# A change to a kernel

A Trainium2 kernel in raw Bass. Each change is traced through the code before it is run; then its result is given, and at the end why.

## The inputs

From the reference program:

~~~python
kernel_name = 'mk_xattn_seq_d2_seqx_r4_15ef7e'
~~~

The reference program's inputs, by name, type and shape:

~~~text
x: float32 [2, 512, 512]
ctx_2048: float32 [2, 1024, 512]
mask_Bx1xSxS2_ff0: float32 [2, 1, 512, 1024]
L0_xattn_Wq: float32 [512, 512]
L0_xattn_bq: float32 [512]
L0_xattn_Wk: float32 [512, 128]
L0_xattn_bk: float32 [128]
L0_xattn_Wv: float32 [512, 128]
L0_xattn_bv: float32 [128]
L0_xattn_Wo: float32 [512, 512]
L0_xattn_bo: float32 [512]
L0_xattn_gamma: float32 [512]
L0_xattn_beta: float32 [512]
L1_xattn_ln1_scale: float32 [512]
L1_xattn_ln1_offset: float32 [512]
L1_xattn_wq1: float32 [512, 2048]
L1_xattn_bq1: float32 [2048]
L1_xattn_wk1: float32 [512, 2048]
L1_xattn_bk1: float32 [2048]
L1_xattn_wv1: float32 [512, 2048]
L1_xattn_bv1: float32 [2048]
L1_xattn_wo1: float32 [2048, 512]
L1_xattn_bo1: float32 [512]
L1_xattn_bias_k1: float32 [1, 1, 16, 128]
L1_xattn_bias_v1: float32 [1, 1, 16, 128]
L1_xattn_ln2_scale: float32 [512]
L1_xattn_ln2_offset: float32 [512]
L1_xattn_wq2: float32 [512, 2048]
L1_xattn_bq2: float32 [2048]
L1_xattn_wk2: float32 [512, 2048]
L1_xattn_bk2: float32 [2048]
L1_xattn_wv2: float32 [512, 2048]
L1_xattn_bv2: float32 [2048]
L1_xattn_wo2: float32 [2048, 512]
L1_xattn_bo2: float32 [512]
L1_xattn_bias_k2: float32 [1, 1, 16, 128]
L1_xattn_bias_v2: float32 [1, 1, 16, 128]
L1_xattn_ln_mlp_scale: float32 [512]
L1_xattn_ln_mlp_offset: float32 [512]
L1_xattn_w_fc1: float32 [512, 2048]
L1_xattn_b_fc1: float32 [2048]
L1_xattn_w_fc2: float32 [2048, 512]
L1_xattn_b_fc2: float32 [512]
~~~

## The kernel

This version passes the check below. Parts that the changes do not touch are left out, as marked.

~~~python
from contextlib import ExitStack
import numpy as np
import concourse.bass as bass
from concourse import mybir
F32 = mybir.dt.float32
F32R = mybir.dt.float32r
BF16 = mybir.dt.bfloat16
F16 = mybir.dt.float16
ALU = mybir.AluOpType
ACT = mybir.ActivationFunctionType
AX = mybir.AxisListType
P = 128
B, L, S, D = 2, 512, 1024, 512
# ... lines 14 to 16 left out
LAYERS, HEADS, KD = 2, 16, 128
PAIRS = HEADS // 2
F = 2048
FPAIRS = F // 256
# ... lines 21 to 24 left out
Q_ORDER = (0, 0, 1, 1, 0, 2)
K_ORDER = (0, 1, 0, 1, 2, 0)
STACK = HD * len(Q_ORDER)
VW = 64
STEPS0 = LT * GROUPS
# ... lines 30 to 41 stand in the diff
U_B = U_END[-1] + 12 + U_MLP
F_Q0, F_K0, F_Q1, F_K1, F_V = 0, (1, 2), 3, (4, 5), (6, 7, 8, 9)
FS_K0, FS_K1, FS_V, FS_Q0, FS_Q1 = (0, 1), (2, 3), (4, 5, 6, 9), 7, 8
F_PAIR = 10
QK_B = 2 + LAYERS * PAIRS + FPAIRS // 2
V_B = LAYERS * PAIRS
# ... lines 48 to 51 left out
def build(nc, d):
    with ExitStack() as ctx:
        sems = {}
        def sem(name):
            sems[name] = ctx.enter_context(nc.semaphore(name))
            return sems[name]
        start = (nc.sbuf_base + 31) // 32 * 32
        at = [start]
# ... lines 60 to 74 left out
        ident = sb("ident", [P, P], F32)
# ... lines 76 to 83 left out
        region = at[0]
# ... lines 85 to 93 left out
        at[0] = loop0
# ... lines 95 to 97 left out
        at[0] = inputs_at = end0
# ... lines 99 to 105 left out
        ends = [at[0]]
        at[0] = parts_at
        parts = sb("parts", [P, 3, 512], BF16, 2)
        at[0] = inputs_at
# ... lines 110 to 113 left out
        at[0] = region
# ... lines 115 to 117 left out
        projected_at = at[0]
# ... lines 119 to 122 left out
        turned_at = at[0]
# ... lines 124 to 126 left out
        pextb = sb("pextb", [P, 256], F32, 2)
# ... lines 128 to 131 left out
        nm = sb("nm", [P, STEPS], F32)
        pext = sb("pext", [P, STEPS], F32)
        sums = sb("sums", [P, STEPS], F32)
        z = sb("z", [P, STEPS], F32)
        r = sb("r", [P, STEPS], F32)
        ends.append(at[0])
# ... lines 138 to 144 stand in the diff
        assert at[0] <= turned_at
        assert max(ends) <= nc.sbuf_usable_end, (max(ends), nc.sbuf_usable_end)
        ps_s = [ctx.enter_context(nc.psum_tensor(f"ps_s{i}", [P, S], F32)) for i in range(2)]
        ps_t = [ctx.enter_context(nc.psum_tensor(f"ps_t{i}", [P, 512], F32)) for i in range(2)]
        ps_m = [ctx.enter_context(nc.psum_tensor(f"ps_m{i}", [P, 512], F32)) for i in range(2)]
        scr_k = nc.dram_tensor("scr_k", [2, P, 3, 512], BF16, kind="Internal").ap()
        scr_q = nc.dram_tensor("scr_q", [4, P, 3, 512], BF16, kind="Internal").ap()
        const_in = sem("const_in")
        xres_in, kv_in, ctx_in, x_in = sem("xres_in"), sem("kv_in"), sem("ctx_in"), sem("x_in")
        mask_in, row_in, rows0_in = sem("mask_in"), sem("row_in"), sem("rows0_in")
        qk_in, v_in, o_in, bv_in = sem("qk_in"), sem("v_in"), sem("o_in"), sem("bv_in")
        scr_out, stack_in = sem("scr_out"), sem("stack_in")
        out_done = sem("out_done")
        const_made = sem("const_made")
        in_hi, in_lo, kv_lo = sem("in_hi"), sem("in_lo"), sem("kv_lo")
        qk_hi, qk_lo = sem("qk_hi"), sem("qk_lo")
        v_hi, v_lo = sem("v_hi"), sem("v_lo")
        o_hi, o_lo = sem("o_hi"), sem("o_lo")
        bank_filled = sem("bank_filled")
        bank_free = sem("bank_free")
        part_done = sem("part_done")
        v3_done = sem("v3_done")
        s0_filled, raw0_done, max0_done, exp0_done = sem("s0_filled"), sem("raw0_done"), sem("max0_done"), sem("exp0_done")
        t0_filled, t0_hi, t0_lo = sem("t0_filled"), sem("t0_hi"), sem("t0_lo")
        pv0_done, pv0_free = sem("pv0_done"), sem("pv0_free")
        a0_done = sem("a0_done")
        row_added = sem("row_added")
        var_done, sqrt_done, ln_done = sem("var_done"), sem("sqrt_done"), sem("ln_done")
        turn_filled, h_done, h_hi, h_lo = sem("turn_filled"), sem("h_done"), sem("h_hi"), sem("h_lo")
        col_done = sem("col_done")
        proj_hi, proj_lo = sem("proj_hi"), sem("proj_lo")
        s_filled, raw_done, nm_done, exp_done = sem("s_filled"), sem("raw_done"), sem("nm_done"), sem("exp_done")
        t_filled, t_hi, t_lo = sem("t_filled"), sem("t_hi"), sem("t_lo")
        px_copied, c_hi, c_lo = sem("px_copied"), sem("c_hi"), sem("c_lo")
        den_done = sem("den_done")
        g_hi, g_lo, mlp_out = sem("g_hi"), sem("g_lo"), sem("mlp_out")
        out_ready, batch_done = sem("out_ready"), sem("batch_done")
        apart_sp, apart_pe, apart_dve = sem("apart_sp"), sem("apart_pe"), sem("apart_dve")
        dve_step = sem("dve_step")
        block = ctx.enter_context(nc.Block())
        def f32(t):
            return t.bitcast(F32)
        def k_half(h, i):
            return [x[:, i * 512:(i + 1) * 512] for x in kT[h]]
        def q_all(h):
            return [x[:] for x in qT[h]]
        def v_tiles(i):
            return [x[:, 2 * i:2 * i + 2, :] for x in v]
# ... lines 193 to 195 left out
        def _(sp):
# ... lines 197 to 207 left out
            def load_v(use, src):
                sp.wait_ge(v_lo, use + 1)
# ... lines 210 to 213 left out
            def load_bv(k, f):
                sp.wait_ge(proj_lo, 2 + F_PAIR * k)
                sp.dma_start(bv_row[:], d["bv"][f, :].partition_broadcast(P)).then_inc(bv_in, 16)
# ... lines 217 to 278 left out
        def _(pool):
# ... lines 280 to 290 left out
            def lo_qk(use, slot):
                pool.wait_ge(qk_hi, 2 * use + slot + 1)
                flat = [w[:, slot].rearrange("p c n -> p (c n)") for w in wa]
                lo(flat[1], stg_qk[:, slot, :], flat[0]).then_inc(qk_lo, 1)
            def lo_v(use):
                pool.wait_ge(v_hi, use + 1)
                flat = [w[:, 2].rearrange("p c n -> p (c n)") for w in wa]
                lo(flat[1], stg_v[:], flat[0]).then_inc(v_lo, 1)
# ... lines 299 to 314 left out
            with pool.Fori(0, B) as b:
# ... lines 316 to 321 left out
                for y in range(LAYERS):
                    def lo_proj(k, dst):
                        pool.wait_ge(proj_hi, F0 + k + 1)
                        x = proj[k % 2][:]
                        if len(dst[1].shape) == 3:
                            x = x.rearrange("p (s n) -> p s n", s=2)
                        lo(dst[1], x, dst[0]).then_inc(proj_lo, 1)
                    def lo_c(j):
                        pool.wait_ge(c_hi, 4 * it + j + 1)
                        h, off = j // 2, (j % 2) * 256
                        lo(cT[1][:, h, off:off + 256], cf[j % 2][:], cT[0][:, h, off:off + 256]).then_inc(c_lo, 1)
                    f0 = y * PAIRS
                    it = b * V_B + f0
                    F0 = it * F_PAIR
                    if y == 0:
                        lo_qk(b * QK_B + 2, 0)
                        lo_qk(b * QK_B + 2, 1)
                        lo_v(it)
                        for i in range(2):
# ... lines 341 to 348 stand in the diff
                    lo_proj(FS_Q1, q_all(1))
                    lo_proj(FS_V[3], v_tiles(3))
                    pool.wait_ge(ln_done, (b * 3 + y + 1) * LT)
                    add_row(b * TURNS + 1 + y)
                    lo_qk(b * QK_B + 3 + f0, 0)
                    lo_qk(b * QK_B + 3 + f0, 1)
                    with pool.Fori(0, PAIRS - 1) as pr:
                        it = b * V_B + f0 + pr
                        f = f0 + pr
                        F0 = (it + 1) * F_PAIR
                        lo_c(0)
# ... lines 360 to 379 stand in the diff
                    lo_c(0)
                    if more:
                        lo_proj(FS_K0[0], k_half(0, 0))
                    lo_o(b * O_B + f0 + PAIRS - 1)
                    if more:
# ... lines 385 to 396 stand in the diff
                lo_o(b * O_B + V_B)
                for j in range(FPAIRS // 2):
                    more = j < FPAIRS // 2 - 1
                    if more:
                        lo_qk(b * QK_B + 3 + V_B + j, 0)
                    lo_o(b * O_B + V_B + 2 * j + 1)
# ... lines 403 to 406 left out
        def _(act):
            def copy(out, in_):
                return nc.scalar.activation(out, in_, ACT.Copy)
            def split_w0(use, w):
                act.wait_ge(qk_in, 16 * (use + 1))
                copy(w[0][:].rearrange("p (s c) n -> p s (c n)", s=2), stg_qk[:]).then_inc(qk_hi, 2)
            def split_qk(use, slot):
                act.wait_ge(qk_in, 16 * (use + 1))
                copy(wa[0][:, slot].rearrange("p c n -> p (c n)"), stg_qk[:, slot, :]).then_inc(qk_hi, 1)
            def split_v(use):
                act.wait_ge(v_in, 16 * (use + 1))
                copy(wa[0][:, 2].rearrange("p c n -> p (c n)"), stg_v[:]).then_inc(v_hi, 1)
            def split_o(use):
                act.wait_ge(o_in, 16 * (use + 1))
                copy(wo[0][:], stg_o[:]).then_inc(o_hi, 1)
# ... lines 422 to 424 left out
            def turn_hi(k):
                for i, c in enumerate(TURN_ORDER):
                    act.wait_ge(h_done, CT * k + i + 1)
                    copy(hT[0][:, c, :], h_fea[:, c, :]).then_inc(h_hi, 1)
            with act.Fori(0, B) as b:
                act.wait_ge(kv_in, 16 * (b + 1))
                copy(w0kv[0][:], st_kv[:]).then_inc(in_hi, 1)
                act.wait_ge(ctx_in, 16 * (b + 1))
                for c in range(CT):
                    copy(ctxT[0][:, c, :], st_ctx[:, c, :]).then_inc(in_hi, 1)
                act.wait_ge(x_in, 16 * (b + 1))
                copy(hT[0][:], st_x[:]).then_inc(in_hi, 1)
# ... lines 437 to 462 left out
                for i, c in enumerate(TURN_ORDER):
                    act.wait_ge(turn_filled, CT * (b * TURNS) + i + 1)
                    copy(hT[0][:, c, :], turned_bank(c)).then_inc(h_hi, 1)
                for y in range(LAYERS):
                    def hi_proj(n, k, dst):
                        act.wait_ge(bank_free, n0 + n + 3)
                        x = proj[k % 2][:]
                        if len(dst[0].shape) == 3:
                            x = x.rearrange("p (s n) -> p s n", s=2)
                        copy(dst[0], x).then_inc(proj_hi, 1)
# ... lines 473 to 478 left out
                                             scale=SCALE1, accum_out=sums[:, i:i + 1]).then_inc(exp_done, 1)
                    def turned(t):
                        off = (t % 2) * P
                        for q in range(2):
# ... lines 483 to 491 stand in the diff
                    f0 = y * PAIRS
                    it = b * V_B + f0
                    T = it * STEPS
                    n0 = b * U_B + (U_PROJ0 if y == 0 else U_END[y - 1])
                    start, vs = (T_START, T_V) if y == 0 else (L_START, L_V)
                    if y == 0:
                        split_qk(b * QK_B + 2, 0)
                        split_qk(b * QK_B + 2, 1)
                        split_v(it)
                        root(b * TURNS)
                        for i in range(2):
                            hi_proj(T_K0[i], FS_K0[i], k_half(0, i))
                        for i in range(2):
# ... lines 505 to 511 stand in the diff
                    exp(0)
                    hi_proj(start + S_Q1, FS_Q1, q_all(1))
                    hi_proj(start + S_V3, FS_V[3], v_tiles(3))
                    exp(1)
# ... lines 516 to 520 left out
                    split_qk(b * QK_B + 3 + f0, 1)
                    with act.Fori(0, PAIRS - 1) as pr:
                        it = b * V_B + f0 + pr
                        f = f0 + pr
                        T = it * STEPS
# ... lines 526 to 551 stand in the diff
                    more = y + 1 < LAYERS
                    pvs = L_PV if more else E_PV
                    for t in range(2, STEPS):
                        turned(t)
# ... lines 556 to 561 stand in the diff
                        if t == 2:
# ... lines 563 to 573 stand in the diff
                def gelu(fp):
                    act.wait_ge(g_lo, (b * FPAIRS + fp) * 2 + 2)
                    for i in range(2):
                        act.wait_ge(bank_filled, b * U_B + U_B - U_MLP + 2 * fp + i + 1)
                        nc.scalar.activation(g[i][:], ps_m[i][:], ACT.Gelu,
                                             bias=colf[:, fp * 2 + i:fp * 2 + i + 1]).then_inc(bank_free, 1)
                    for i in range(2):
                        act.wait_ge(bank_free, b * U_B + U_B - U_MLP + 2 * fp + i + 3)
                        copy(gT[fp % 2][i][0][:], g[i][:]).then_inc(g_hi, 1)
                gelu(0)
                for j in range(FPAIRS // 2):
                    more = j < FPAIRS // 2 - 1
# ... lines 586 to 596 left out
        def _(pe):
            def passes(out, lhs, rhs, n_tiles, start=True, stop=True):
                for c in range(n_tiles):
                    for i, (x, y) in enumerate(PASSES):
                        mm = nc.tensor.matmul(out, lhs(x, c), rhs(y, c), start=start and c == 0 and i == 0,
# ... lines 602 to 605 left out
            def turn(k, src, ready=None):
                for lt in range(LT):
                    if ready is not None:
                        pe.wait_ge(ln_done, ready + lt + 1)
                    for c in TURN_ORDER:
                        mm = nc.tensor.transpose(turned_bank(c)[:, lt * P:(lt + 1) * P],
                                                 src[:, lt, c * P:(c + 1) * P], ident[:])
                        if lt == LT - 1:
                            mm.then_inc(turn_filled, 1)
# ... lines 615 to 618 left out
            with pe.Fori(0, B) as b:
# ... lines 620 to 626 left out
                for i in range(4):
                    free(nb + 2 + i)
                    for s in range(2):
                        st = 2 * i + s
                        mm = passes(ps_m[i % 2][:, s * 256:(s + 1) * 256],
# ... lines 632 to 695 left out
                n0 = nb + U_PROJ0
# ... lines 697 to 700 left out
                for lt in range(LT):
                    free(n0 + T_OUT + lt)
                    passes(ps_m[(T_OUT + lt) % 2][:], lambda x, c: hT[x][:, c, lt * P:(lt + 1) * P],
                           lambda y, c: w0o[y][:, c, :], CT).then_inc(bank_filled, 1)
                for y in range(LAYERS):
                    def project(n, slot, h, src, tokens):
                        free(n0 + n)
                        passes(ps_m[n % 2][:], lambda x, c: wa[x][:, slot, c, h * P:(h + 1) * P],
                               lambda q, c: src[q][:, c, tokens], CT).then_inc(bank_filled, 1)
                    def project_k(n, h, i):
                        project(n, 1, h, ctxT, slice(i * 512, (i + 1) * 512))
                    def project_q(n, h):
                        project(n, 0, h, hT, slice(0, L))
                    def project_v(n, i):
                        free(n0 + n)
                        for s in range(2):
                            st = 2 * i + s
                            mm = passes(ps_m[n % 2][:, s * 256:(s + 1) * 256],
                                        lambda x, c: ctxT[x][:, c, st * P:(st + 1) * P],
                                        lambda q, c: wa[q][:, 2, c, :], CT)
                        mm.then_inc(bank_filled, 1)
                    def projected(k):
                        pe.wait_ge(proj_lo, F0 + k + 3)
                    def extra_logits(n, k, h):
                        free(n0 + n)
                        projected(k)
                        for lt in range(LT):
                            for x in range(2):
                                mm = nc.tensor.matmul(ps_m[n % 2][:, 2 * lt:2 * lt + 2],
                                                      qT[h][x][:, lt * P:(lt + 1) * P], bkx[:, h, :],
                                                      start=x == 0, stop=x == 1)
                        mm.then_inc(bank_filled, 1)
                    def scores(t):
                        h, lt = t // LT % 2, t % LT
                        for n in range(2):
                            mm = passes(ps_s[t % 2][:, n * 512:(n + 1) * 512],
                                        lambda x, c: qT[h][x][:, lt * P:(lt + 1) * P],
                                        lambda q, c: kT[h][q][:, n * 512:(n + 1) * 512], 1)
                        mm.then_inc(s_filled, 1)
                    def turned(t):
                        pe.wait_ge(exp_done, T + t + 1)
                        for q in range(2):
                            pe.wait_ge(t_lo, 2 * (T + t) + q + 1)
                            for s in range(4):
                                st = 4 * q + s
                                mm = nc.tensor.transpose(ps_t[q][:, s * P:(s + 1) * P],
# ... lines 747 to 758 stand in the diff
                    def output(ns, h, lts):
                        pe.wait_ge(c_lo, 4 * it + 2 * h + 2)
                        for n, lt in zip(ns, lts):
                            free(n0 + n)
                            passes(ps_m[n % 2][:], lambda x, c: cT[x][:, h, lt * P:(lt + 1) * P],
                                   lambda q, c: wo[q][:, h, :], 1).then_inc(bank_filled, 1)
                    f0 = y * PAIRS
                    it = b * V_B + f0
                    F0, T = it * F_PAIR, it * STEPS
                    if y == 0:
                        start, vs = T_START, T_V
                        pe.wait_ge(qk_lo, 2 * (b * QK_B + 2) + 4)
                        for i in range(2):
                            project_k(T_K0[i], 0, i)
                        for i in range(2):
                            project_k(T_K1[i], 1, i)
# ... lines 775 to 781 stand in the diff
                    project_q(start + S_Q0, 0)
                    pe.wait_ge(col_done, 2 * (it + 1))
                    extra_logits(start + S_EX0, FS_Q0, 0)
                    scores(0)
                    project_q(start + S_Q1, 1)
# ... lines 787 to 792 left out
                    scores(3)
                    with pe.Fori(0, PAIRS - 1) as pr:
                        it = b * V_B + f0 + pr
                        f = f0 + pr
                        F0, T = (it + 1) * F_PAIR, it * STEPS
                        n0 = nb + U_LOOP[y] + pr * U_PAIR
                        turned(2)
                        projected(FS_Q1 - F_PAIR)
                        scores(4)
                        projected(-1)
                        values(PV[0], 0)
                        pe.wait_ge(qk_lo, 2 * (b * QK_B + 3 + f) + 4)
                        project_q(Q0, 0)
                        turned(3)
                        scores(5)
                        project_k(K0[0], 0, 0)
                        turned(4)
                        scores(6)
# ... lines 811 to 831 stand in the diff
                        turned(8)
                        scores(10)
                        values(PV[3], 3)
                        pe.wait_ge(v_lo, b * V_B + f + 3)
# ... lines 836 to 848 stand in the diff
                    more = y + 1 < LAYERS
                    pvs, out0, out1 = (L_PV, L_OUT0, L_OUT1) if more else (E_PV, E_OUT0, E_OUT1)
                    turned(2)
                    projected(FS_Q1 - F_PAIR)
                    scores(4)
                    projected(-1)
                    values(pvs[0], 0)
                    if more:
                        pe.wait_ge(qk_lo, 2 * (b * QK_B + 2 + f0 + PAIRS) + 4)
                        project_k(L_K0[0], 0, 0)
                    turned(3)
                    scores(5)
                    if more:
                        project_k(L_K0[1], 0, 1)
                    turned(4)
                    scores(6)
                    values(pvs[1], 1)
# ... lines 866 to 882 stand in the diff
                pe.wait_ge(h_lo, CT * (b * TURNS + 4))
                def hidden(fp):
                    slot = fp % 2
                    pe.wait_ge(qk_lo, 2 * (b * QK_B + 2 + V_B + fp // 2) + slot + 3)
                    for i in range(2):
                        free(n0 + 2 * fp + i)
                        passes(ps_m[i][:], lambda x, c: wa[x][:, slot, c, i * P:(i + 1) * P],
                               lambda q, c: hT[q][:, c, :], CT).then_inc(bank_filled, 1)
                def product(fp):
                    pe.wait_ge(o_lo, b * O_B + V_B + fp + 2)
                    for i in range(2):
                        pe.wait_ge(g_lo, (b * FPAIRS + fp) * 2 + i + 3)
                        for lt in range(LT):
                            mm = passes(ps_s[lt // 2][:, (lt % 2) * 512:(lt % 2 + 1) * 512],
# ... lines 897 to 899 left out
                    mm.then_inc(mlp_out, 1)
# ... lines 901 to 906 left out
        def _(dve):
# ... lines 908 to 926 left out
            def norm(k, eps, between):
                for lt in range(LT):
                    mm = nc.vector.bn_stats(stats[:, lt, :], x_res[:, lt, :])
                link(mm)
                apart()
                for lt in range(LT):
                    mm = nc.vector.bn_aggr(mean_var[:, lt, :], stats[:, lt, :])
# ... lines 934 to 961 left out
            with dve.Fori(0, B) as b:
# ... lines 963 to 1062 left out
                n0 = nb + U_PROJ0
# ... lines 1064 to 1071 left out
                for y in range(LAYERS):
                    def column(kind, h):
                        return cols[:, bass.ds(at_cols + kind * HEADS + h, 1)]
                    def add_column(n, k, kind, h):
                        dve.wait_ge(bank_filled, n0 + n + 1)
                        dve.wait_ge(proj_lo, F0 + k + 1)
                        nc.vector.tensor_scalar(proj[k % 2][:], ps_m[n % 2][:], column(kind, h), None, ALU.add)\
                            .then_inc(bank_free, 1)
                    def add_bv(n, k):
                        dve.wait_ge(bank_filled, n0 + n + 1)
                        dve.wait_ge(proj_lo, F0 + k + 1)
                        nc.vector.tensor_tensor(proj[k % 2][:].rearrange("p (s n) -> p s n", s=2),
                                                ps_m[n % 2][:].rearrange("p (s n) -> p s n", s=2),
                                                bv_row[:].unsqueeze(1).to_broadcast([P, 2, 256]), ALU.add)\
                            .then_inc(bank_free, 1)
# ... lines 1087 to 1091 left out
                    def extra_logits(n, h):
                        dve.wait_ge(bank_filled, n0 + n + 1)
# ... lines 1094 to 1096 left out
                    def maxima(t, extra=None):
                        h, lt, i = t // LT % 2, t % LT, t % STEPS
                        dve.wait_ge(s_filled, T + t + 1)
                        nc.vector.tensor_reduce(nmx[:, i:i + 1], ps_s[t % 2][:], AX.X, ALU.max, negate=True)\
                            .then_inc(raw_done, 1)
                        dve.wait_ge(raw_done, T + t + 1)
                        if extra is not None:
                            dve.wait_ge(bank_free, n0 + extra + 3)
                        nc.vector.tensor_scalar(nm[:, i:i + 1], nmx[:, i:i + 1], nlb[:, h, lt:lt + 1], SCALE1,
                                                ALU.min, ALU.mult).then_inc(nm_done, 1)
                    def turned(t):
                        off = (t % 2) * P
                        for q in range(2):
                            dve.wait_ge(t_hi, 2 * (T + t) + q + 1)
                            part = [x[:, 4 * q:4 * q + 4, off:off + P] for x in pT[t // 2 % 2]]
                            nc.vector.tensor_tensor(part[1], ps_t[q][:].rearrange("p (s n) -> p s n", s=4),
                                                    f32(part[0]), sub).then_inc(t_lo, 1)
# ... lines 1114 to 1119 stand in the diff
                                                       scalar=column(3, h), in1=ps_m[n % 2][:, 0:256],
                                                       op0=ALU.mult, op1=ALU.add).then_inc(bank_free, 1)
                    def denominators(h):
                        hs = slice(h * LT, (h + 1) * LT)
                        dve.wait_ge(exp_done, T + (h + 1) * LT)
                        nc.vector.tensor_tensor(z[:, hs], sums[:, hs], pext[:, hs], ALU.add).then_inc(den_done, 1)
                        dve.wait_ge(den_done, 4 * it + 2 * h + 1)
                        nc.vector.reciprocal(r[:, hs], z[:, hs]).then_inc(den_done, 1)
                    def output(ns, h, lts):
                        dve.wait_ge(den_done, 4 * it + 2 * h + 2)
                        for n, lt in zip(ns, lts):
                            dve.wait_ge(bank_filled, n0 + n + 1)
                            t = h * LT + lt
                            nc.vector.scalar_tensor_tensor(
                                out=x_res[:, lt, :], in0=ps_m[n % 2][:], scalar=r[:, t:t + 1],
                                in1=x_res[:, lt, :], op0=ALU.mult, op1=ALU.add).then_inc(bank_free, 1)
                    f0 = y * PAIRS
                    it = b * V_B + f0
                    F0, T = it * F_PAIR, it * STEPS
                    at_cols = y * 4 * HEADS
                    if y == 0:
                        start, vs = T_START, T_V
# ... lines 1142 to 1144 left out
                        dve.wait_ge(bank_free, n0 + LT + 2)
                        apart()
                        norm(b * TURNS, EPS0, k0)
                        for lt in range(LT):
                            mm = normal(x_res, lt)
                        link(mm)
                        dve.wait_ge(rows0_in, 16 * (b + 1))
                        for i, op in enumerate((ALU.mult, ALU.add)):
                            for lt in range(LT):
                                mm = nc.vector.tensor_tensor(x_res[:, lt, :], x_res[:, lt, :], stg_o[:, i, :], op)
                            link(mm)
                        for i in range(2):
                            add_column(T_K1[i], FS_K1[i], 1, 1)
                    else:
                        n0, start, vs = nb + U_END[y - 1], L_START, L_V
                        dve.wait_ge(bank_free, n0 + L_OUT1[LT - 1] + 3)
                        apart()
# ... lines 1162 to 1168 stand in the diff
                    extra_columns(it)
                    features(b * TURNS + 1 + y, y * 2 * CT)
                    add_bv(vs[2], FS_V[2])
                    add_column(start + S_Q0, FS_Q0, 0, 0)
                    extra_logits(start + S_EX0, 0)
# ... lines 1174 to 1184 left out
                    with dve.Fori(0, PAIRS - 1) as pr:
                        it = b * V_B + f0 + pr
                        F0, T = (it + 1) * F_PAIR, it * STEPS
                        n0 = nb + U_LOOP[y] + pr * U_PAIR
                        at_this = y * 4 * HEADS + pr * 2
# ... lines 1190 to 1208 stand in the diff
                                at_cols = at_next
                            if t == 2:
                                extra_columns(it + 1)
                                add_column(Q0, F_Q0, 0, 0)
                                denominators(0)
                            if t == 3:
                                add_column(K0[0], F_K0[0], 1, 0)
# ... lines 1216 to 1225 stand in the diff
                            if t == 8:
                                dve.wait_ge(bv_in, 16 * (it + 2))
# ... lines 1228 to 1236 stand in the diff
                    more = y + 1 < LAYERS
                    pvs, out0, out1 = (L_PV, L_OUT0, L_OUT1) if more else (E_PV, E_OUT0, E_OUT1)
                    at_this, at_next = y * 4 * HEADS + (PAIRS - 1) * 2, (y + 1) * 4 * HEADS
                    for t in range(2, STEPS):
                        turned(t)
# ... lines 1242 to 1267 stand in the diff
                apart()
                norm(b * TURNS + 3, EPS1, lambda: None)
                tokens_normal()
                features(b * TURNS + 3, LAYERS * 2 * CT)
# ... lines 1272 to 1333 left out
~~~

## The check

Each version is built for the chip and then run in the instruction-level simulator with its race detector on. The run must end, and the outputs must be finite and agree with the reference within bounds. A version can fail by a data race, a semaphore race, a deadlock, NaN or inf, wrong values, a read of memory that it has not written, or a refusal by the build. The simulator fills memory that was never written with NaN and refuses most reads of bytes that still belong to an earlier tile.

## Change 1, to the kernel above

~~~diff
--- before.py
+++ after.py
@@ -30,12 +30,12 @@
 STEPS = 2 * LT
 T_OUT, T_K0, T_K1, T_V, T_START = 0, (4, 5), (6, 7), (8, 9, 10), 11
 S_Q0, S_EX0, S_Q1, S_V3, S_EX1, U_START = range(6)
-PV = (0, 3, 9, 15)
-Q0, K0, EX0, OUT0, Q1 = 1, (2, 4), 5, (6, 7, 8, 10), 11
-K1, EX1, V, OUT1 = (12, 13), 14, (16, 17, 20, 22), (18, 19, 21, 23)
-L_PV, L_K0, L_OUT0, L_K1 = (0, 3, 7, 10), (1, 2), (4, 5, 6, 8), (9, 11)
-L_OUT1, L_V, L_START = (12, 13, 14, 15), (16, 17, 18), 19
-E_PV, E_OUT0, E_OUT1 = (0, 1, 5, 7), (2, 3, 4, 6), (8, 9, 10, 11)
+PV = (0, 3, 8, 15)
+Q0, K0, EX0, OUT0, Q1 = 1, (2, 4), 5, (6, 7, 9, 11), 10
+K1, EX1, V, OUT1 = (12, 13), 14, (16, 17, 19, 21), (18, 20, 22, 23)
+L_PV, L_K0, L_OUT0, L_K1 = (0, 3, 7, 11), (1, 2), (4, 6, 8, 10), (5, 9)
+L_V, L_OUT1, L_START = (12, 17, 18), (13, 14, 15, 16), 19
+E_PV, E_OUT0, E_OUT1 = (0, 1, 4, 7), (2, 3, 5, 6), (8, 9, 10, 11)
 U_PROJ0, U_TAIL, U_PAIR, U_LAST, U_MLP = 10, T_START + U_START, 24, L_START + U_START, 2 * FPAIRS
 U_LOOP = [U_PROJ0 + U_TAIL + y * ((PAIRS - 1) * U_PAIR + U_LAST) for y in range(LAYERS)]
 U_END = [u + (PAIRS - 1) * U_PAIR for u in U_LOOP]
@@ -138,7 +138,6 @@
         at[0] = turned_at
         h_tok = sb("h_tok", [P, LT, D], F32)
         h_fea = sb("h_fea", [P, CT, L], F32)
-        print("layout", region, projected_at - region, turned_at - region, at[0] - region, inputs_at - region, ends[0]-region, ends[1]-region,ends[2]-region, nc.sbuf_usable_end-region)
         at[0] = projected_at
         g = sb("g", [P, L], F32, 2)
         gT = [[sb(f"gT{k}{i}_", [P, L], F32R, 2) for i in range(2)] for k in range(2)]
@@ -341,8 +340,8 @@
                             lo_proj(FS_K0[i], k_half(0, i))
                         for i in range(2):
                             lo_proj(FS_K1[i], k_half(1, i))
-                    for i in range(2):
-                        lo_proj(FS_V[i], v_tiles(i))
+                        lo_proj(FS_V[0], v_tiles(0))
+                    lo_proj(FS_V[1], v_tiles(1))
                     lo_turn(b * TURNS + 1 + y)
                     lo_proj(FS_V[2], v_tiles(2))
                     lo_proj(FS_Q0, q_all(0))
@@ -360,20 +359,20 @@
                         lo_proj(F_Q0, q_all(0))
                         lo_o(b * O_B + f)
                         lo_proj(F_K0[0], k_half(0, 0))
-                        lo_v(b * V_B + f + 1)
                         lo_c(1)
                         lo_proj(F_K0[1], k_half(0, 1))
+                        lo_v(b * V_B + f + 1)
                         lo_c(2)
                         lo_proj(F_Q1, q_all(1))
                         lo_proj(F_K1[0], k_half(1, 0))
                         lo_proj(F_K1[1], k_half(1, 1))
                         lo_c(3)
                         lo_proj(F_V[0], v_tiles(0))
+                        lo_qk(b * QK_B + 4 + f, 0)
                         lo_proj(F_V[1], v_tiles(1))
-                        lo_qk(b * QK_B + 4 + f, 0)
+                        lo_qk(b * QK_B + 4 + f, 1)
                         lo_proj(F_V[2], v_tiles(2))
                         lo_proj(F_V[3], v_tiles(3))
-                        lo_qk(b * QK_B + 4 + f, 1)
                     it = b * V_B + f0 + PAIRS - 1
                     F0 = (it + 1) * F_PAIR
                     more = y + 1 < LAYERS
@@ -385,12 +384,14 @@
                         lo_proj(FS_K0[1], k_half(0, 1))
                         lo_v(b * V_B + f0 + PAIRS)
                     lo_c(1)
+                    if more:
+                        lo_proj(FS_K1[0], k_half(1, 0))
                     lo_c(2)
                     if more:
-                        lo_proj(FS_K1[0], k_half(1, 0))
+                        lo_proj(FS_K1[1], k_half(1, 1))
                     lo_c(3)
                     if more:
-                        lo_proj(FS_K1[1], k_half(1, 1))
+                        lo_proj(FS_V[0], v_tiles(0))
                 lo_turn(b * TURNS + 3)
                 pool.wait_ge(ln_done, (b * 3 + 3) * LT)
                 add_row(b * TURNS + 3)
@@ -483,9 +484,10 @@
                             act.wait_ge(t_filled, 2 * (T + t) + q + 1)
                             copy(pT[t // 2 % 2][0][:, 4 * q:4 * q + 4, off:off + P],
                                  ps_t[q][:].rearrange("p (s n) -> p s n", s=4)).then_inc(t_hi, 1)
-                    def c_halves(n, j):
+                    def extra_weights(n, j):
                         act.wait_ge(bank_filled, n0 + n + 1)
                         copy(pextb[j % 2][:], ps_m[n % 2][:, 256:512]).then_inc(px_copied, 1)
+                    def c_halves(n, j):
                         act.wait_ge(bank_free, n0 + n + 3)
                         h, off = j // 2, (j % 2) * 256
                         copy(cT[0][:, h, off:off + 256], cf[j % 2][:]).then_inc(c_hi, 1)
@@ -505,7 +507,8 @@
                             hi_proj(T_K1[i], FS_K1[i], k_half(1, i))
                     root(b * TURNS + 1 + y)
                     for i in range(2):
-                        hi_proj(vs[i], FS_V[i], v_tiles(i))
+                        if y == 0 or i > 0:
+                            hi_proj(vs[i], FS_V[i], v_tiles(i))
                     turn_hi(b * 3 + y)
                     hi_proj(vs[2], FS_V[2], v_tiles(2))
                     hi_proj(start + S_Q0, FS_Q0, q_all(0))
@@ -526,26 +529,34 @@
                         n0 = b * U_B + U_LOOP[y] + pr * U_PAIR
                         for t in range(2, STEPS + 2):
                             turned(t)
+                            if t == 3:
+                                hi_proj(Q0, F_Q0, q_all(0))
+                            if t == 4:
+                                hi_proj(K0[0], F_K0[0], k_half(0, 0))
+                            if t == 5:
+                                hi_proj(K0[1], F_K0[1], k_half(0, 1))
+                            if t == 8:
+                                hi_proj(K1[1], F_K1[1], k_half(1, 1))
+                            if t == 9:
+                                hi_proj(V[1], F_V[1], v_tiles(1))
                             exp(t + 2)
                             if t % 2 == 0:
+                                extra_weights(PV[t // 2 - 1], t // 2 - 1)
                                 c_halves(PV[t // 2 - 1], t // 2 - 1)
-                            if t == 2:
-                                hi_proj(Q0, F_Q0, q_all(0))
+                            if t == 3:
                                 split_o(b * O_B + f)
-                            if t == 3:
-                                hi_proj(K0[0], F_K0[0], k_half(0, 0))
+                            if t == 5:
                                 split_v(b * V_B + f + 1)
-                            if t == 4:
-                                hi_proj(K0[1], F_K0[1], k_half(0, 1))
-                            if t == 6:
+                            if t == 7:
                                 hi_proj(Q1, F_Q1, q_all(1))
-                            if t == 7:
                                 hi_proj(K1[0], F_K1[0], k_half(1, 0))
-                                hi_proj(K1[1], F_K1[1], k_half(1, 1))
-                            if t >= STEPS:
-                                for i in range(2 * (t - STEPS), 2 * (t - STEPS) + 2):
-                                    hi_proj(V[i], F_V[i], v_tiles(i))
-                                split_qk(b * QK_B + 4 + f, t - STEPS)
+                            if t == 8:
+                                hi_proj(V[0], F_V[0], v_tiles(0))
+                                split_qk(b * QK_B + 4 + f, 0)
+                            if t == 9:
+                                split_qk(b * QK_B + 4 + f, 1)
+                                hi_proj(V[2], F_V[2], v_tiles(2))
+                                hi_proj(V[3], F_V[3], v_tiles(3))
                     it = b * V_B + f0 + PAIRS - 1
                     T = it * STEPS
                     n0 = b * U_B + U_END[y]
@@ -556,6 +567,8 @@
                         if t + 2 < STEPS:
                             exp(t + 2)
                         if t % 2 == 0:
+                            extra_weights(pvs[t // 2 - 1], t // 2 - 1)
+                        if t % 2 == 0:
                             c_halves(pvs[t // 2 - 1], t // 2 - 1)
                         if t in (2, 3) and more:
                             hi_proj(L_K0[t - 2], FS_K0[t - 2], k_half(0, t - 2))
@@ -563,11 +576,12 @@
                             split_o(b * O_B + f0 + PAIRS - 1)
                         if t == 3 and more:
                             split_v(b * V_B + f0 + PAIRS)
-                    if more:
-                        hi_proj(L_K1[0], FS_K1[0], k_half(1, 0))
+                        if t in (5, 6) and more:
+                            hi_proj(L_K1[t - 5], FS_K1[t - 5], k_half(1, t - 5))
+                    extra_weights(pvs[3], 3)
                     c_halves(pvs[3], 3)
                     if more:
-                        hi_proj(L_K1[1], FS_K1[1], k_half(1, 1))
+                        hi_proj(L_V[0], FS_V[0], v_tiles(0))
                 root(b * TURNS + 3)
                 turn_hi(b * 3 + 2)
                 split_o(b * O_B + V_B)
@@ -747,12 +761,12 @@
                                                          p[t % 2][:, st * P:(st + 1) * P], ident[:])
                             mm.then_inc(t_filled, 1)
                     def values(n, j):
-                        h = j // 2
                         free(n0 + n)
                         for s in range(2):
                             t = 2 * j + s
                             nc.tensor.transpose(ps_m[n % 2][:, 256 + s * P:256 + (s + 1) * P],
                                                 pext[:, t:t + 1].to_broadcast([P, P]), ident[:])
+                        h = j // 2
                         pe.wait_ge(t_lo, 2 * (T + 2 * j + 2) + 2)
                         passes(ps_m[n % 2][:, 0:256], lambda x, st: v[x][:, st, h * P:(h + 1) * P],
                                lambda q, st: pT[j % 2][q][:, st, :], ST).then_inc(bank_filled, 1)
@@ -775,7 +789,7 @@
                     else:
                         n0, start, vs = nb + U_END[y - 1], L_START, L_V
                     pe.wait_ge(v_lo, it + 2)
-                    for i in range(3):
+                    for i in range(y, 3):
                         project_v(vs[i], i)
                     turn(b * TURNS + 1 + y, h_tok, (b * 3 + y) * LT)
                     pe.wait_ge(h_lo, CT * (b * TURNS + 2 + y))
@@ -811,21 +825,21 @@
                         values(PV[1], 1)
                         project_k(K0[1], 0, 1)
                         turned(5)
+                        scores(7)
                         pe.wait_ge(col_done, 2 * (it + 2))
                         extra_logits(EX0, F_Q0, 0)
-                        scores(7)
                         pe.wait_ge(o_lo, b * O_B + f + 2)
                         output(OUT0[0:1], 0, [0])
                         turned(6)
                         output(OUT0[1:2], 0, [1])
                         projected(F_K0[1])
                         scores(8)
+                        values(PV[2], 2)
                         output(OUT0[2:3], 0, [2])
-                        values(PV[2], 2)
-                        output(OUT0[3:4], 0, [3])
-                        project_q(Q1, 1)
                         turned(7)
                         scores(9)
+                        project_q(Q1, 1)
+                        output(OUT0[3:4], 0, [3])
                         project_k(K1[0], 1, 0)
                         project_k(K1[1], 1, 1)
                         extra_logits(EX1, F_Q1, 1)
@@ -836,13 +850,12 @@
                         project_v(V[0], 0)
                         project_v(V[1], 1)
                         turned(9)
+                        scores(11)
                         output(OUT1[0:1], 1, [0])
-                        scores(11)
+                        project_v(V[2], 2)
                         output(OUT1[1:2], 1, [1])
-                        project_v(V[2], 2)
-                        output(OUT1[2:3], 1, [2])
                         project_v(V[3], 3)
-                        output(OUT1[3:4], 1, [3])
+                        output(OUT1[2:4], 1, [2, 3])
                     it = b * V_B + f0 + PAIRS - 1
                     F0, T = (it + 1) * F_PAIR, it * STEPS
                     n0 = nb + U_END[y]
@@ -866,17 +879,21 @@
                     turned(5)
                     scores(7)
                     pe.wait_ge(o_lo, b * O_B + f0 + PAIRS + 1)
-                    output(out0[0:2], 0, [0, 1])
+                    output(out0[0:1], 0, [0])
+                    if more:
+                        project_k(L_K1[0], 1, 0)
                     turned(6)
+                    output(out0[1:2], 0, [1])
+                    values(pvs[2], 2)
                     output(out0[2:3], 0, [2])
-                    values(pvs[2], 2)
+                    if more:
+                        project_k(L_K1[1], 1, 1)
                     output(out0[3:4], 0, [3])
                     turned(7)
-                    if more:
-                        project_k(L_K1[0], 1, 0)
                     values(pvs[3], 3)
                     if more:
-                        project_k(L_K1[1], 1, 1)
+                        pe.wait_ge(v_lo, b * V_B + f0 + PAIRS + 2)
+                        project_v(L_V[0], 0)
                     output(out1, 1, range(LT))
                 n0 = nb + U_B - U_MLP
                 turn(b * TURNS + 3, h_tok, (b * 3 + 2) * LT)
@@ -1114,6 +1131,7 @@
                     def extra_value(n, j):
                         h = j // 2
                         dve.wait_ge(px_copied, 4 * it + j + 1)
+                        dve.wait_ge(bank_filled, n0 + n + 1)
                         if j >= 2:
                             dve.wait_ge(c_lo, 4 * it + j - 1)
                         nc.vector.scalar_tensor_tensor(out=cf[j % 2][:], in0=pextb[j % 2][:],
@@ -1162,7 +1180,7 @@
                     section(b * DVE_B + DVE_PROJ0 + DVE_OUT0 + y * DVE_NORM, DVE_OUT0 if y == 0 else DVE_NORM)
                     def v01():
                         dve.wait_ge(bv_in, 16 * (it + 1))
-                        for i in range(2):
+                        for i in range(y, 2):
                             add_bv(vs[i], FS_V[i])
                     norm(b * TURNS + 1 + y, EPS1, v01)
                     tokens_normal()
@@ -1190,19 +1208,14 @@
                         at_next = at_this + 2
                         for t in range(2, STEPS + 2):
                             turned(t)
+                            if t == 6:
+                                output(OUT0[1:2], 0, [1])
+                            maxima(t + 2, {6: EX0, 8: EX1}.get(t))
                             if t == 5:
                                 extra_logits(EX0, 0)
-                            if t == 6:
-                                output(OUT0[1:2], 0, [1])
+                                output(OUT0[0:1], 0, [0])
                             if t == 9:
                                 output(OUT1[0:1], 1, [0])
-                            maxima(t + 2, {6: EX0, 8: EX1}.get(t))
-                            if t == 5:
-                                output(OUT0[0:1], 0, [0])
-                            if t == 6:
-                                output(OUT0[2:3], 0, [2])
-                            if t == 9:
-                                output(OUT1[1:2], 1, [1])
                             if t % 2 == 0:
                                 at_cols = at_this
                                 extra_value(PV[t // 2 - 1], t // 2 - 1)
@@ -1216,10 +1229,11 @@
                             if t == 4:
                                 add_column(K0[1], F_K0[1], 1, 0)
                             if t == 6:
-                                output(OUT0[3:4], 0, [3])
-                                add_column(Q1, F_Q1, 0, 1)
+                                output(OUT0[2:3], 0, [2])
                                 denominators(1)
                             if t == 7:
+                                add_column(Q1, F_Q1, 0, 1)
+                                output(OUT0[3:4], 0, [3])
                                 add_column(K1[0], F_K1[0], 1, 1)
                                 add_column(K1[1], F_K1[1], 1, 1)
                                 extra_logits(EX1, 1)
@@ -1228,9 +1242,9 @@
                                 add_bv(V[0], F_V[0])
                                 add_bv(V[1], F_V[1])
                         add_bv(V[2], F_V[2])
-                        output(OUT1[2:3], 1, [2])
+                        output(OUT1[1:2], 1, [1])
                         add_bv(V[3], F_V[3])
-                        output(OUT1[3:4], 1, [3])
+                        output(OUT1[2:4], 1, [2, 3])
                     it = b * V_B + f0 + PAIRS - 1
                     F0, T = (it + 1) * F_PAIR, it * STEPS
                     n0 = nb + U_END[y]
@@ -1242,26 +1256,29 @@
                         if t + 2 < STEPS:
                             maxima(t + 2)
                         if t == 5:
-                            denominators(0)
-                            output(out0[0:2], 0, [0, 1])
+                            output(out0[0:1], 0, [0])
                         if t == 6:
                             denominators(1)
-                            output(out0[2:3], 0, [2])
+                            output(out0[1:2], 0, [1])
                         if t % 2 == 0:
                             at_cols = at_this
                             extra_value(pvs[t // 2 - 1], t // 2 - 1)
                         at_cols = at_next
                         if t in (2, 3) and more:
                             add_column(L_K0[t - 2], FS_K0[t - 2], 1, 0)
+                        if t == 3:
+                            denominators(0)
+                        if t == 6:
+                            output(out0[2:3], 0, [2])
+                        if t in (5, 6) and more:
+                            add_column(L_K1[t - 5], FS_K1[t - 5], 1, 1)
                         if t == 6:
                             output(out0[3:4], 0, [3])
-                        if t == 7 and more:
-                            add_column(L_K1[0], FS_K1[0], 1, 1)
                     at_cols = at_this
                     extra_value(pvs[3], 3)
                     if more:
-                        at_cols = at_next
-                        add_column(L_K1[1], FS_K1[1], 1, 1)
+                        dve.wait_ge(bv_in, 16 * (it + 2))
+                        add_bv(L_V[0], FS_V[0])
                     output(out1, 1, range(LT))
                 section(b * DVE_B + DVE_PROJ0 + DVE_OUT0 + LAYERS * DVE_NORM, DVE_NORM)
                 dve.wait_ge(bank_free, nb + U_B - U_MLP + 2)
~~~

### Trace

1. The hunks, in order.
- Constants: renumbers the `ps_m` uses; `U_PAIR` 24, `L_START` 19 and the E range 0 to 11 are kept.
- Removes a `print`.
- Pool start: `FS_V[0]` only for y 0.
- Pool pair loop: moves `lo_v` and both `lo_qk`.
- Pool last pair: `FS_K1` earlier, adds `FS_V[0]`.
- ACT: splits `extra_weights` (`pextb`, `px_copied`) from `c_halves`.
- ACT start: skips `vs[0]` for y 1.
- ACT pair loop and last pair: reorder `hi_proj` and the splits, add `hi_proj(L_V[0])`.
- PE `values`: moves `h = j // 2`.
- PE start: `range(y, 3)`.
- PE pair loop and last pair: reorder, add a `v_lo` wait and `project_v(L_V[0], 0)`.
- DVE `extra_value`: adds a `bank_filled` wait.
- DVE `v01`: `range(y, 2)`.
- DVE pair loop and last pair: reorder, move `denominators(0)` to t 3, add a `bv_in` wait and `add_bv(L_V[0])`.

2. Do `bank_filled` and `bank_free` still count up in the same order? The pair loop on PE runs values 0, Q0 1, K 2, values 3, K 4, EX0 5, out 6, out 7, values 8, out 9, Q1 10, out 11, K 12, K 13, EX1 14, values 15, V 16, V 17, out 18, V 19, out 20, V 21, out 22, out 23. DVE frees 0 and 1 at t2, 2 at t3, 3 and 4 at t4, 5 and 6 at t5, 7 to 9 at t6, 10 to 14 at t7, 15 to 17 at t8, 18 at t9, then 19 to 23. For b 0, y 0, `U_LOOP[0]` = 10 + 17 = 27, so trips 0, 3 and 6 start at 27, 99 and 171. The body of `free` is left out. Both sequences match over all 24 uses.

3. The last pair with `more`, n0 = 195. PE runs values 0, K 1, K 2, values 3, out 4, K1 5, out 6, values 7, out 8, K1 9, out 10, values 11, V 12, out 13 to 16, and layer 1 adds V 17 and 18. DVE frees 0 and 1 at t2, 2 at t3, 3 at t4, 4 and 5 at t5, 6 to 10 at t6, then 11, 12 and 13 to 16. `v01` frees 17 and `add_bv(vs[2])` frees 18. The wait `n0 + L_OUT1[LT - 1] + 3` follows the constant, now use 16. Without `more`, both engines give values 0, 1, out 2, 3, values 4, out 5, 6, values 7, out 8 to 11. No use is doubled or lost.

4. `proj_hi` and `proj_lo` need k ascending. In the pair loop ACT runs Q0 (0) at t3, 1 at t4, 2 at t5, 3 and 4 at t7, 5 and 6 at t8, 7 to 9 at t9. ACT's full order is c0, Q0, o, K, c1, K, v, c2, Q1, K, K, c3, V0, qk0, V1, qk1, V2, V3, which is Pool's order item for item. In the last pair both run c0, K(0), o, K(1), v, c1, K(2), c2, K(3), c3, V(4), and layer 1 continues 5, 6, 7, 8, 9. For y 0, Pool's `FS_V[0]` sits inside the `if`, so each pair still has ten increments.

5. Is there a wait cycle in the pair loop? `projected` waits `F0 + k + 3`, so `F0 + k + 1` means the lo half of k − 2.
- t5 to t6: `scores(8)` needs lo 2; ACT's t5 `hi_proj(K0[1])` needs only DVE's t4 free of use 4.
- t7: DVE's `add_column(K1[1])` needs lo 3. ACT issues `hi_proj(Q1)` after `exp(9)`, and `maxima(9)` precedes `add_column(Q1)` on DVE, so it arrives.
- t8: PE's `turned(8)` follows EX1, which needs use 12 free and lo 3. Neither depends on ACT's t8. `add_bv(V[1])` needs lo 5, whose hi half ACT issues right after `turned(8)`.
- t9: out 18 needs `c_lo` 4·it + 4 from Pool's c3. `add_bv(V[3])` needs lo 7, whose hi half ACT issues before `exp(11)`.
Every wait points backwards.

6. A cycle in the last pair? ACT's t5 `hi_proj` of use 5 needs DVE's t5 `add_column` (lo 0). ACT's t6 `hi_proj` of use 9 needs DVE's t6, where use 7 needs `px_copied`, which ACT issues earlier in t6. PE's `turned(7)` follows out 10, which needs use 8 free. `pe.wait_ge(v_lo, ... + PAIRS + 2)` = 10 equals layer 1's `it + 2`, and is met by `lo_v(8)` at t3. Nothing circles.

7. Overwrites of operands still being read. The Trainium skill, PSUM — Partial Sum Buffer, states that matmuls complete in program order, and warns that the increment must sit on the producing instruction; `passes(...).then_inc(bank_filled, 1)` does that.
- `kT[1]` in the last pair: `project_k(L_K1[0])` follows `scores(7)`, and the chain `bank_filled`, `bank_free`, `hi_proj` orders the write.
- `v` tiles 0 and 1: `project_v(L_V[0])` follows `values(pvs[3], 3)`, with the same chain.
- `qT[1]`: Q1 follows `scores(7)`.
- `wa` slot 0 is split at t8, after ACT's wait for use 10. Slot 1 is split at t9, after the wait for use 13. Slot 2 is split at t5, after the previous trip's `hi_proj(V[3])`.
- `wo` is split at t3, behind `t_filled` of a transpose that follows the earlier out 23.
- `ps_s`: `scores(7)`, `(9)`, `(11)` follow `turned(5)`, `(7)`, `(9)` and their `exp_done` waits.

8. The same page warns that ACT and DVE reading one bank together collide. DVE's `extra_value` still waits `px_copied` at 4·it + j + 1 before touching `ps_m[n % 2]`, and `extra_weights` runs once per j in both loops, j 3 of the last pair included. `pextb[j % 2]` is rewritten only after `c_halves` has waited `bank_free` for its reader. The added `bank_filled` wait is already met.

9. DVE neighbours. `extra_logits(EX0, 0)` now follows `maxima(7)`, which reads `nlb[:, 1]`; its write lines are left out. `maxima(8, EX0)` waits `bank_free` at `EX0 + 3`. `denominators(0)` at t3 waits `exp_done` T + 4, and `den_done` keeps head 0 before head 1. The two updates of each `x_res[:, lt]` lie at least five uses apart (6 and 11 is the closest), tied by PE's wait in `free`. The dropped `at_cols = at_next` fed only `add_column`, and layer 1 resets it.

10. The new read of `bv_row`. The wait `16 * (it + 2)` = 144 is the value `v01` uses for it 8. `load_bv(8, ·)` waits `proj_lo` ≥ 82, reached when trip 6 ends, and the next load waits 92, after lo 9 of this group. The operands are those of every other `add_bv`: one PSUM input, one SBUF input. Where SP issues this load in its queue is left out.

11. The printed lines show matching counts, no wait cycle and no unordered overwrite. The riskiest new accesses are the early writes of `kT[1]` and `v` in the last pair, closed by `act.wait_ge(bank_free, n0 + n + 3)` behind PE's order. Next is the early `bv_row` read, closed by `dve.wait_ge(bv_in, 16 * (it + 2))`. The version is expected to pass.

Verdict before the run: it passes the check (chance of passing: 82 in 100).

### Result

The version passed the check.

## Why change 1 passed

A near version failed with a data race:

~~~text
PsumBankConflict: PSUM bank conflict (core 0): Activation READ(ps_m0) and the earlier PE WRITE(ps_m0) both use PSUM bank 6, partitions 0-31, and nothing orders them: the earlier instruction is PE instruction #3829 and engine Activation is only synchronized with PE instructions through #3810.
Prior Instruction I-5248 :  PE Matmult out=[dt.float32@ps_m0_set:[[512, 128], [1, 256]]] in=[dt.float32r@pT0_0_116_set+1024:[[2048, 128], [1, 256]], dt.float32r@v0_112_set+1024:[[2048, 128], [1, 128]]] start_tensor_calc=False stop_tensor_calc=False tile_size=(128, 128) tile_position=(0, 0) 
[cut]
~~~

From that version to this one (the hunks that bear on the fault; 11 others are left out):

~~~diff
--- before.py
+++ after.py
@@ -175,5 +175,5 @@
         s_filled, raw_done, nm_done, exp_done = sem("s_filled"), sem("raw_done"), sem("nm_done"), sem("exp_done")
         t_filled, t_hi, t_lo = sem("t_filled"), sem("t_hi"), sem("t_lo")
-        px_filled, px_copied, c_hi, c_lo = sem("px_filled"), sem("px_copied"), sem("c_hi"), sem("c_lo")
+        px_copied, c_hi, c_lo = sem("px_copied"), sem("c_hi"), sem("c_lo")
         den_done = sem("den_done")
         g_hi, g_lo, mlp_out = sem("g_hi"), sem("g_lo"), sem("mlp_out")
@@ -486,5 +486,5 @@
                                  ps_t[q][:].rearrange("p (s n) -> p s n", s=4)).then_inc(t_hi, 1)
                     def extra_weights(n, j):
-                        act.wait_ge(px_filled, 4 * it + j + 1)
+                        act.wait_ge(bank_filled, n0 + n + 1)
                         copy(pextb[j % 2][:], ps_m[n % 2][:, 256:512]).then_inc(px_copied, 1)
                     def c_halves(n, j):
@@ -755,12 +761,10 @@
                                                          p[t % 2][:, st * P:(st + 1) * P], ident[:])
                             mm.then_inc(t_filled, 1)
-                    def extra_weights(n, j):
+                    def values(n, j):
                         free(n0 + n)
                         for s in range(2):
                             t = 2 * j + s
-                            mm = nc.tensor.transpose(ps_m[n % 2][:, 256 + s * P:256 + (s + 1) * P],
-                                                     pext[:, t:t + 1].to_broadcast([P, P]), ident[:])
-                        mm.then_inc(px_filled, 1)
-                    def values(n, j):
+                            nc.tensor.transpose(ps_m[n % 2][:, 256 + s * P:256 + (s + 1) * P],
+                                                pext[:, t:t + 1].to_broadcast([P, P]), ident[:])
                         h = j // 2
                         pe.wait_ge(t_lo, 2 * (T + 2 * j + 2) + 2)
@@ -808,5 +812,4 @@
                         n0 = nb + U_LOOP[y] + pr * U_PAIR
                         turned(2)
-                        extra_weights(PV[0], 0)
                         projected(FS_Q1 - F_PAIR)
                         scores(4)
~~~

The exposed place is `values` and ACT's `extra_weights`. `ps_m[n % 2]` is `[P, 512]` fp32, 2 KiB per partition, one bank. PE puts two transposes in columns 256:512 and accumulates the `v` by `pT` product in columns 0:256. ACT copies 256:512 into `pextb`.

The rule comes from the Trainium skill, PSUM — Partial Sum Buffer: two engines on one bank and quadrant collide even at disjoint columns, so the guard goes by bank. The message agrees.

In the near version ACT waited `px_filled`, raised by the last transpose, while PE went on into `values`. The message names that write: I-5248, a 256-column matmul into `ps_m0` from `pT0_0` and `v0`, PE instruction #3829, with ACT synchronized only through #3810. The Activation read is likely `copy(pextb[j % 2][:], ps_m[n % 2][:, 256:512])`.

The same copy stands in the passing version behind `act.wait_ge(bank_filled, n0 + n + 1)`. That count is raised by `passes(...).then_inc(bank_filled, 1)` at the end of `values`, after every PE write of that use. DVE's `extra_value` waits `px_copied` before it reads the bank and raises `bank_free`, so ACT and DVE also take turns. A chip run: not run.

The trace in hindsight. The forecast was right. Steps 2 to 6 supported it: matching use orders on PE and DVE, no wait cycle. Step 2 is false in "10 + 17 = 27" and "27, 99 and 171": `U_START` is 5, `U_TAIL` 16, so 26, 98 and 170. Step 3's "n0 = 195" is 194. The offsets shift all engines alike. Step 8 closed ACT against DVE on `ps_m` but never tested ACT's read against PE's matmul, the near version's fault, and step 11 ranked other accesses riskiest. Steps 2, 5 and 9 rested on the unprinted `free`, step 9 on the `nlb` write, step 10 on SP's load; the pass settles these for the simulator.

To carry over. When a PSUM read is split out or moved, check that its wait counts the last PE write into that bank and quadrant for that use, not just the write of the columns it reads, or that PE waits for the read before it writes there again.
